# A change to a kernel

A Trainium2 kernel in raw Bass. Each change is traced through the code before it is run; then its result is given, and at the end why.

## The inputs

The reference program's inputs, by name, type and shape:

~~~text
x: float32 [8, 128, 512]
ctx_4096: float32 [8, 128, 512]
pos_BxS2: int32 [8, 128]
mask_BxSxS2_bk0: bool [8, 128, 128]
mask_Bx1x4096_ff1: float32 [8, 1, 512]
mask_BxSxS2_ik0: int32 [8, 128, 128]
L0_xattn_position_bias: float32 [32, 128, 128]
L0_xattn_ln_weight: float32 [512]
L0_xattn_w_q: float32 [4096, 512]
L0_xattn_w_k: float32 [4096, 512]
L0_xattn_w_v: float32 [4096, 512]
L0_xattn_w_out: float32 [512, 4096]
L0_ffn_W_base: float32 [512, 512]
L0_ffn_b_base: float32 [512]
L0_ffn_W_router: float32 [8, 512]
L0_ffn_b_router: float32 [8]
L0_ffn_lora_A: float32 [8, 512, 16]
L0_ffn_lora_B: float32 [8, 16, 512]
L1_xattn_Wq: float32 [64, 128]
L1_xattn_bq: float32 [64]
L1_xattn_Wk: float32 [64, 128]
L1_xattn_bk: float32 [64]
L1_xattn_Wv: float32 [64, 128]
L1_xattn_bv: float32 [64]
L1_xattn_Wo: float32 [128, 64]
L1_xattn_bo: float32 [128]
L1_ffn_weight: int8 [512, 512]
L1_ffn_weight_scales: float16 [512]
L1_ffn_bias: float16 [1, 512]
L2_xattn_Wq: float32 [512, 4096]
L2_xattn_Wk: float32 [512, 1024]
L2_xattn_Wv: float32 [512, 1024]
L2_xattn_Wo: float32 [4096, 512]
L2_ffn_w1: float32 [1376, 512]
L2_ffn_w2: float32 [1376, 512]
L2_ffn_w3: float32 [512, 1376]
L3_xattn_Wq: float32 [512, 4096]
L3_xattn_Wk: float32 [512, 1024]
L3_xattn_Wv: float32 [512, 1024]
L3_xattn_Wo: float32 [4096, 512]
L3_xattn_q_norm_w: float32 [128]
L3_xattn_k_norm_w: float32 [128]
L3_ffn_A_w: float32 [512, 512]
L3_ffn_B_w: float32 [512, 512]
L3_ffn_Wq_w: float32 [16, 512]
L3_ffn_keys: float32 [64, 16]
~~~

## The kernel

This version passes the check below. Parts that the changes do not touch are left out, as marked.

~~~python
import math
from contextlib import ExitStack
import numpy as np
import concourse.bass as bass
from concourse import mybir
F32 = mybir.dt.float32
F32R = mybir.dt.float32r
BF16 = mybir.dt.bfloat16
F16 = mybir.dt.float16
I32 = mybir.dt.int32
I8 = mybir.dt.int8
U8 = mybir.dt.uint8
# ... lines 13 to 196 left out
class Place:
    def __init__(self, g, per, n):
        self.before = g * per + n if n or not isinstance(g, int) else g * per
# ... lines 200 to 204 left out
class Plan:
    def __init__(self, name, hpg, own_kv=False, kvb=1, rope=False, qknorm=False, out_every=2, scale=1.0,
                 whole_scores=True):
        self.name, self.hpg, self.own_kv, self.kvb = name, hpg, own_kv, kvb
        self.rope, self.qknorm, self.out_every, self.scale = rope, qknorm, out_every, scale
        self.whole_scores = whole_scores
        self.groups = H // hpg
        self.kvh = hpg if own_kv else 1
        self.keys = kvb * P
        self.vcols = self.kvh * P
        self.v_per = BANK // self.vcols
        self.v_tiles = NB * kvb // self.v_per
# ... lines 217 to 220 left out
    def k_keys(self):
        if self.qknorm:
            return [("kt", t) for t in range(4)]
        return [("k", h, half) for h in range(self.kvh) for half in range(2)]
    def v_keys(self):
        return [] if self.qknorm else [("v", t) for t in range(self.v_tiles)]
# ... lines 227 to 229 left out
    def in_segment(self, j, last):
        return not (last and j + 2 >= self.hpg), not (last and j == self.hpg - 1), not last and j == self.hpg - 1
    def first_a(self):
        order = []
        for head in (0, 1):
            order += self.q_keys(head) + ([("ss", head)] if self.qknorm else [])
        return order + (self.joint_keys() if self.qknorm else self.k_keys() + self.v_keys())
    def segment_a(self, j, last=False):
# ... lines 238 to 240 left out
        ss = [("ss", j + 2)] if q_next and self.qknorm else []
        if not kv_next:
            return q + ss + out
        if self.qknorm:
            return q + self.joint_keys(ss)[:-1] + out[:2] + self.joint_keys()[-1:] + out[2:]
        return q[:1] + self.k_keys() + q[1:] + out + self.v_keys()
    def a_order(self, last=False):
        return [key for j in range(self.hpg) for key in self.segment_a(j, last)]
# ... lines 249 to 258 left out
    def segment_w(self, j, last=False):
        q = [("q", j + 3)] if not (last and j + 3 >= self.hpg) else []
# ... lines 261 to 264 left out
    def w_order(self, last=False):
        return [w for j in range(self.hpg) for w in self.segment_w(j, last)]
    def all_w(self):
        order = self.first_w()
        for g in range(self.groups):
            for kind, n, *slot in self.w_order(g == self.groups - 1):
                order.append((kind, g + n, *slot) if slot else (kind, g * self.hpg + n))
# ... lines 272 to 287 left out
class Rounding:
# ... lines 289 to 308 left out
    def piece(self, g, n, last):
        before = sum(self.sizes[:n])
        column = g * (self.per_group * NF4_BLOCK) + (self.share.first + before) * NF4_BLOCK
# ... lines 312 to 405 left out
def attention_stage(nc, plan, x, ident, ctx_t, h_t, pieces_in, mask_in=None, bias_in=None, rope_sb=None, kq_norm_in=None,
                    nf4=None, lnw_in=None):
    st = Stage(nc, plan.name)
    hpg, keys, kvh, kvb = plan.hpg, plan.keys, plan.kvh, plan.kvb
    rope, qknorm = plan.rope, plan.qknorm
# ... lines 411 to 415 left out
    if qknorm:
# ... lines 417 to 425 left out
    whole = plan.whole_scores
# ... lines 427 to 429 left out
    v = st.sb("v", [P, 1, NB * kvb, plan.vcols])
# ... lines 431 to 452 left out
    if qknorm:
# ... lines 454 to 472 left out
    (split_done, a_ready, a_hi, a_used, s_ready, shift_ready, exp_done, inv_ready, norm_done,
     t_ready, t_hi, t_used, o_ready, o_hi, o_used, own, pool_set, pool_own) = (st.sem(n) for n in (
         "split_done", "a_ready", "a_hi", "a_used", "s_ready", "shift_ready", "exp_done",
# ... lines 476 to 491 left out
    n_set = 1 + (3 if qknorm else 0)
# ... lines 493 to 510 left out
    with nc.Block() as block:
        @block.sync
        def _(sp):
            norm.on_sync(sp)
            if qknorm:
# ... lines 516 to 519 left out
            def load_piece(place):
                if place.filled:
                    sp.wait_ge(split_done, place.last_but_one)
                sp.dma_start(raw[:, place.slot, :], pieces_in[bass.ds(place.before, 1), :, :].rearrange("o p n -> p (o n)")
# ... lines 524 to 532 left out
            def group(g, last):
                w = Orders(g, last).w
                for j in range(hpg):
                    for key in plan.segment_w(j, last):
                        load_piece(w[key])
                    if biased and plan.in_segment(j, last)[0]:
                        sp.wait_ge(bias_ready, g * hpg + (j + 1))
                        load_bias(g * hpg + (j + 2), j % 2)
            body(sp, group)
        @block.gpsimd
        def _(pool):
            def split_piece(key, place, steps):
                src = raw[:, place.slot, :]
                kind, n = key[0], key[-1]
                dst = {"q": lambda p: wq[:, n % 2, p, :, :], "o": lambda p: wo[:, n % 2, p, :],
                       "k": lambda p: wkv[:, p, :, 0, :] if qknorm else wk[:, n, p, :, :],
                       "v": lambda p: wkv[:, p, :, 1, :] if qknorm else wv[:, p, :, n, :]}[kind]
# ... lines 550 to 587 left out
            if qknorm:
# ... lines 589 to 612 left out
            if qknorm:
# ... lines 614 to 616 left out
            def group(g, last):
                o = Orders(g, last)
                steps = Steps(pool, pool_own, g * n_group_w + n_first_w)
                for j in range(hpg):
# ... lines 621 to 626 left out
                    before = 1 if rope and (j + 1) % plan.out_every == 0 else 0 if rope else 2
                    pieces = plan.segment_w(j, last)
                    for n, key in enumerate(pieces + [None]):
                        if early and n == min(before, len(pieces)):
                            norm_weights((j + 1) % 2, g * hpg + (j + 1))
                        if n == min(before, len(pieces)):
# ... lines 633 to 645 left out
                    if score_next and NS == 4 and not kv_next:
                        norm_weights((j + 1) % 2, g * hpg + (j + 1), (0,))
# ... lines 648 to 650 left out
                    if score_next and not early:
                        norm_weights((j + 1) % 2, g * hpg + (j + 1), halves)
                    if biased and q_next:
                        make_bias(j % 2, g * (hpg // 2) + (j // 2 + 2), (g * hpg + (j + 2)) * NS)
            body(pool, group)
        @block.tensor
        def _(pe):
            def tile_of_a(place):
                if place.filled:
                    pe.wait_ge(a_used, place.last_but_one)
# ... lines 661 to 694 left out
            def values(o):
                for key in plan.v_keys():
                    out = tile_of_a(o.a[key])
                    for i in range(plan.v_per):
                        n = key[1] * plan.v_per + i
                        b, src = n // kvb, (ctx_t, h_t)[n % kvb]
# ... lines 701 to 727 left out
            def weighed(j, head, n):
                col = (j if plan.own_kv else 0) * P
                pe.wait_ge(o_used, head * 2 + (n + 1))
                for t in range(n * NS // 2, (n + 1) * NS // 2):
                    pe.wait_ge(t_used, head * NS + (t + 3))
                    for i in range(bps):
                        b = t * bps + i
                        for s in range(kvb):
                            cols = slice((i * kvb + s) * P, (i * kvb + s + 1) * P)
                            ins = nc.tensor.matmul(pout[:, n, (b % 4) * P:(b % 4 + 1) * P],
                                                   v[:, HI, b * kvb + s, col:col + P], pt[:, t % 2, HI, cols],
                                                   start=s == 0, stop=s == kvb - 1)
# ... lines 740 to 748 left out
            def parts_ready(o, key):
                if rope:
                    pe.wait_ge(rot_lo, o.rot[key].through)
                else:
                    pe.wait_ge(a_used, o.a[key].through)
            norm.on_tensor(pe)
            o = Orders()
            if qknorm:
                pe.wait_ge(pool_set, n_set)
            for head in (0, 1):
# ... lines 759 to 761 left out
                if qknorm:
                    query_squares(o, head, 2 * (head + 1))
            pe.wait_ge(split_done, o.w["k", 0, kvh - 1].through)
            if qknorm:
# ... lines 766 to 777 left out
            def group(g, last):
                o = Orders(g, last)
                for j in range(hpg):
                    head = g * hpg + j
# ... lines 782 to 784 left out
                    kv_head = (j + 1) % hpg if plan.own_kv else 0
# ... lines 786 to 789 left out
                    if j == 0:
                        pe.wait_ge(a_used, g * n_group_a + n_first_a)
# ... lines 792 to 821 left out
                    count = g * (2 * hpg) + (4 + 2 * (j + 1))
                    if qknorm and kv_next:
# ... lines 824 to 834 left out
                    elif qknorm and q_next:
                        query_squares(o, j + 2, count)
                    if out_now:
                        pe.wait_ge(split_done, o.w["o", j].through)
                        pe.wait_ge(o_used, (head + 1) * 2 + 2)
                        if qknorm and kv_next:
# ... lines 841 to 848 left out
                    if kv_next and not qknorm:
# ... lines 850 to 853 left out
        def _(act):
# ... lines 855 to 857 left out
            def query_hi(o, head, half):
# ... lines 859 to 862 left out
                if qknorm:
# ... lines 864 to 870 left out
            def keys_hi(o, side=None):
                for key in plan.k_keys():
                    if side:
                        side("keys", hpg - 1, len(plan.k_keys()))
# ... lines 875 to 886 left out
            def values_hi(o, side=None):
                for key in plan.v_keys():
                    if side:
                        side("values", hpg - 1, len(plan.v_keys()))
# ... lines 891 to 915 left out
            if qknorm:
# ... lines 917 to 923 left out
            if qknorm:
# ... lines 925 to 930 left out
            def group(g, last):
                o = Orders(g, last)
                side = side_steps(act, "scalar", g, last)
                for j in range(hpg):
                    head = g * hpg + j
# ... lines 936 to 967 left out
                    weighed_hi(j, head, 0)
                    weighed_hi(j, head, 1)
                    if q_next and rope and not kv_next:
                        query_hi(o, j + 2, 0)
                    if kv_next:
                        keys_hi(o, side)
                    side("queries_1", j)
                    if q_next:
                        query_hi(o, j + 2, 1)
                    if kv_next:
                        side("exps", j)
                        exps((j + 1) % 2, head + 1, (0, 1))
                    if (j + 1) % plan.out_every == 0:
                        for _ in range(4):
                            side("outputs", j, 4)
                    if kv_next:
                        values_hi(o, side)
                if rounding and last:
                    side("rest", 0)
                    rounding.finish(act)
            body(act, group)
        @block.vector
        def _(dve):
            def whole_used(o, key):
                dve.wait_ge(a_hi, o.hi[key].through)
                dve.sem_inc(a_used, 1)
            def lo(o, key, dst, hi_part, scale=None):
                dve.wait_ge(a_hi, o.hi[key].through)
                src = pa[:, o.a[key].slot, :]
                if scale is None:
                    nc.vector.tensor_tensor(dst, src, hi_part.bitcast(F32), ALU.subtract).then_inc(a_used, 1)
                else:
                    nc.vector.scalar_tensor_tensor(dst, src, scale, hi_part.bitcast(F32), ALU.mult,
                                                   ALU.subtract).then_inc(a_used, 1)
            def rotate(o, key):
                half = key[2]
                tile, cols = half + (2 if key[0] == "k" else 0), slice(half * BANK, (half + 1) * BANK)
                src = pa[:, o.a[key].slot, :]
                dve.wait_ge(a_ready, o.a[key].through)
                parts = o.rot[key[0], key[1], 0].before
                if not isinstance(parts, int) or parts:
                    dve.wait_ge(rot_lo, parts)
                nc.vector.tensor_tensor(rot[:, tile, 0, :], src, cos[:, cols], ALU.mult)
                nc.vector.tensor_tensor(rot[0:64, tile, 1, :], src[64:128, :], sin[0:64, cols], ALU.mult)
                ins = nc.vector.tensor_tensor(rot[64:128, tile, 1, :], src[0:64, :], sin[64:128, cols], ALU.mult)
                ins.then_inc(rot_ready, 1)
                dve.wait_ge(rot_ready, o.rot[key].through)
                dve.sem_inc(a_used, 1)
            def rotated_lo(o, key, dst, hi_part):
                tile = key[2] + (2 if key[0] == "k" else 0)
                dve.wait_ge(rot_hi, o.rot[key].through)
                if whole:
                    dve.sem_inc(rot_lo, 1)
                    return
                nc.vector.tensor_tensor(dst, rot[:, tile, 0, :], hi_part.bitcast(F32), ALU.subtract).then_inc(rot_lo, 1)
            def query_lo(o, head, half):
                if rope:
                    rotate(o, ("q", head, half))
                elif whole:
                    whole_used(o, ("q", head, half))
                else:
                    cols = slice(half * BANK, (half + 1) * BANK)
                    lo(o, ("q", head, half), qt[:, head % 2, LO, cols], qt[:, head % 2, HI, cols])
            def rotated_query_lo(o, head, half):
                cols = slice(half * BANK, (half + 1) * BANK)
                rotated_lo(o, ("q", head, half), qt[:, head % 2, score_parts - 1, cols], qt[:, head % 2, HI, cols])
            def keys_lo(o, side=None):
                if rope:
                    for key in plan.k_keys():
                        rotate(o, key)
                for key in plan.k_keys():
                    if side:
                        side("keys", hpg - 1, len(plan.k_keys()))
                    cols = slice(key[2] * BANK, (key[2] + 1) * BANK)
                    if whole and not rope:
                        whole_used(o, key)
                    else:
                        (rotated_lo if rope else lo)(o, key, kt[:, key[1], score_parts - 1, cols], kt[:, key[1], HI, cols])
            def joint_lo(o, key, steps):
                n = key[1]
                if key[0] == "kt":
                    cols = slice(n * BANK, (n + 1) * BANK)
                    if whole:
                        whole_used(o, key)
                    else:
                        lo(o, key, kt[:, 0, LO, cols], kt[:, 0, HI, cols], kw[:, :])
                    return
                dve.wait_ge(a_hi, o.hi[key].through)
                steps.mark(nc.vector.reduce_sum(kss[:, n // 2, n % 2 * 2:n % 2 * 2 + 2], k2[:, n % 2], AX.X))
                steps.wait()
                dve.sem_inc(a_used, 1)
                if n % 2 == 1:
                    t = n // 2
                    nc.vector.tensor_scalar(kms[:, t, :], kss[:, t, :], 1.0 / P, 1e-6, ALU.mult, ALU.add).then_inc(ms_ready, 1)
            def norm_keys(o, t):
                dve.wait_ge(rs_ready, o.ms["kn", t].through)
                nc.vector.tensor_tensor(kn[:, t % 2, :, :], kn[:, t % 2, :, :],
                                        krs[:, t, :, None].broadcast_to([P, 4, P]), ALU.mult).then_inc(kn_ready, 1)
            def values_lo(o, side=None):
                for key in plan.v_keys():
                    if side:
                        side("values", hpg - 1, len(plan.v_keys()))
                    whole_used(o, key)
            def shifts(slot, head, tiles, steps):
                if not masked:
                    for t in tiles:
                        bs = slice(t * bps, (t + 1) * bps)
                        dve.wait_ge(s_ready, head * NS + (t + 1))
                        steps.mark(nc.vector.reduce_max(top[:, slot, bs], pscore[:, t % 2, :].rearrange("p (b k) -> p b k", k=keys), AX.X))
                        steps.wait()
                        nc.vector.scalar_tensor_tensor(shift[:, slot, bs], top[:, slot, bs], -1.0, qsc[:, slot, bs],
                                                       ALU.mult, ALU.mult).then_inc(shift_ready, 1)
                    return
                if biased:
                    dve.wait_ge(bias_ready, head + 1)
                for t in range(NS):
                    bs = slice(t * bps, (t + 1) * bps)
                    dve.wait_ge(s_ready, head * NS + (t + 1))
                    add = bias[:, bs, :] if biased else neg[:, bs, :]
                    nc.vector.tensor_tensor(prob[:, slot, bs, :], pscore[:, t % 2, :].rearrange("p (b k) -> p b k", k=keys),
                                            add, ALU.add).then_inc(s_used, 1)
                dve.wait_ge(s_used, head * NS + NS)
                steps.mark(nc.vector.reduce_max(top[:, slot, :], prob[:, slot, :, :], AX.X))
                steps.wait()
                if biased:
                    steps.mark(nc.vector.tensor_scalar(valid[:, slot, :], top[:, slot, :], NEG / 2, None, ALU.is_gt))
                nc.vector.tensor_scalar(shift[:, slot, :], top[:, slot, :], -plan.scale, None, ALU.mult).then_inc(shift_ready, 1)
            def inverse(slot, head, steps, halves=(0, 1)):
                if NS == 4:
                    for half in halves:
                        bs = slice(half * 4, half * 4 + 4)
                        dve.wait_ge(exp_done, head * NS + 2 * (half + 1))
                        nc.vector.reciprocal(inv[:, slot, bs], total[:, slot, bs]).then_inc(inv_ready, 1)
                    return
                dve.wait_ge(exp_done, head + 1)
                if not biased:
                    nc.vector.reciprocal(inv[:, slot, :], total[:, slot, :]).then_inc(inv_ready, 1)
                    return
                steps.mark(nc.vector.reciprocal(inv[:, slot, :], total[:, slot, :]))
                steps.wait()
                nc.vector.tensor_tensor(inv[:, slot, :], inv[:, slot, :], valid[:, slot, :], ALU.mult).then_inc(inv_ready, 1)
            def weight_lo(head, t):
                dve.wait_ge(t_hi, head * NS + (t + 1))
                dve.sem_inc(t_used, 1)
            def weighed_lo(j, head, n):
                dve.wait_ge(o_hi, head * 2 + (n + 1))
                cols = slice(n * BANK, (n + 1) * BANK)
                nc.vector.tensor_tensor(ot[:, j % plan.out_every, LO, cols], pout[:, n, :],
                                        ot[:, j % plan.out_every, HI, cols].bitcast(F32),
                                        ALU.subtract).then_inc(o_used, 1)
            def add_output(o, j, batches):
                for b in batches:
                    dve.wait_ge(a_ready, o.a["o", j, b].through)
                    nc.vector.tensor_tensor(x[:, b, :], pa[:, o.a["o", j, b].slot, :], x[:, b, :],
                                            ALU.add).then_inc(a_used, 1)
            def query_scale(o, head):
                key = ("ss", head)
                dve.wait_ge(a_ready, o.a[key].through)
                nc.vector.tensor_scalar(qms[:, head % 2, :], pa[:, o.a[key].slot, 0:NB], P * 1e-6, None, ALU.add
                                        ).then_inc(ms_ready, 1)
                dve.wait_ge(ms_ready, o.ms[key].through)
                dve.sem_inc(a_used, 1)
            NORMED_AFTER = {("kv", 2): 0, ("kv", 4): 1, ("kv", 6): 2, ("kt", 2): 3}
            norm.on_vector(dve)
            dve.sem_inc(t_used, 2)
            dve.sem_inc(o_used, 2)
            if rounding:
                rounding.set_up_on_vector(dve)
            if masked or qknorm:
# ... lines 1137 to 1139 left out
            for head in (0, 1):
# ... lines 1141 to 1144 left out
                if qknorm:
                    query_scale(o, head)
            if qknorm:
# ... lines 1148 to 1158 left out
            own_group = hpg * ((3 if biased else 1) if masked else NS) + (8 if qknorm else 0)
            def group(g, last):
# ... lines 1161 to 1163 left out
                for j in range(hpg):
                    head = g * hpg + j
# ... lines 1166 to 1172 left out
                    if score_next and qknorm:
# ... lines 1174 to 1226 left out
                    if out_now:
                        dve.wait_ge(a_used, o.a["o", j, 0].before)
# ... lines 1229 to 1250 left out
            dve.wait_ge(a_used, (NG - 1) * n_group_a + n_first_a + len(plan.a_order(True)))
# ... lines 1252 to 2201 left out
                nc.scalar.activation(s[:, b, :], s[:, b, :], ACT.Exp, bias=shift[:, b:b + 1]).then_inc(exp_done, 1)
            for b in range(NB):
                act.wait_ge(tr_ready, b + 1)
                if b >= 2:
                    act.wait_ge(o_ready, b - 1)
                nc.scalar.activation(zt[:, b % 2, HI, :, :].rearrange("p c t -> p (c t)"), ptr[:, b % 2, :],
                                     ACT.Copy).then_inc(tr_hi, 1)
        @block.vector
        def _(dve):
            norm.on_vector(dve)
            steps = Steps(dve, own)
            dve.wait_ge(small_loaded, 32)
            steps.mark(nc.vector.tensor_copy(router[:, HI, :, :], raw_r[:, :, :]))
            steps.mark(nc.vector.tensor_copy(keys[:, HI, :], raw_k[:, :]))
            steps.wait()
            nc.vector.tensor_tensor(router[:, LO, :, :], raw_r[:, :, :], router[:, HI, :, :].bitcast(F32),
                                    ALU.subtract).then_inc(small_split, 1)
            nc.vector.tensor_tensor(keys[:, LO, :], raw_k[:, :], keys[:, HI, :].bitcast(F32), ALU.subtract).then_inc(small_split, 1)
            for half in range(2):
                dve.wait_ge(q_hi, half + 1)
                cols = slice(half * BANK, (half + 1) * BANK)
                nc.vector.tensor_tensor(q[:, LO, cols], pq[0:RD3, :], q[:, HI, cols].bitcast(F32), ALU.subtract).then_inc(q_lo, 1)
            dve.wait_ge(s_ready, 1)
            steps.mark(nc.vector.tensor_copy(s[:, :, :].rearrange("p b e -> p (b e)"), ps_[:, :]))
            steps.wait()
            for b in range(NB):
                steps.mark(nc.vector.max(best[:, b, 0:8], s[:, b, :]))
            steps.wait()
            for b in range(NB):
                steps.mark(nc.vector.match_replace(left[:, b, :], best[:, b, 0:8], s[:, b, :], TAKEN))
            steps.mark(nc.vector.tensor_scalar(shift[:, :], best[:, :, 0], -1.0, None, ALU.mult))
            steps.wait()
            for b in range(NB):
                steps.mark(nc.vector.max(best[:, b, 8:16], left[:, b, :]))
            steps.wait()
            for b in range(NB):
                steps.mark(nc.vector.match_replace(left2[:, b, :], best[:, b, 8:16], left[:, b, :], TAKEN))
            steps.wait()
            steps.mark(nc.vector.tensor_scalar(left[:, :, :], left2[:, :, :], TAKEN, None, ALU.is_equal))
            steps.wait()
            dve.sem_inc(shift_ready, 1)
            dve.wait_ge(exp_done, NB)
            steps.mark(nc.vector.tensor_tensor(s[:, :, :], s[:, :, :], left[:, :, :], ALU.mult))
            steps.wait()
            steps.mark(nc.vector.reduce_sum(total[:, :], s[:, :, :], AX.X))
            steps.wait()
            steps.mark(nc.vector.tensor_scalar(total[:, :], total[:, :], 0.5, None, ALU.mult))
            steps.wait()
            steps.mark(nc.vector.reciprocal(inv[:, :], total[:, :]))
            steps.wait()
            steps.mark(nc.vector.tensor_tensor(s[:, :, :], s[:, :, :], inv[:, :, None].broadcast_to([P, NB, E3]), ALU.mult))
            steps.wait()
            def gated(b):
                dve.wait_ge(z_ready, b + 1)
                if b >= 2:
                    dve.wait_ge(tr_ready, b - 1)
                nc.vector.tensor_tensor(zg[:, b % 2, :].rearrange("p (e r) -> p e r", r=R3),
                                        pz[:, b % 2, :].rearrange("p (e r) -> p e r", r=R3),
                                        s[:, b, :, None].broadcast_to([P, E3, R3]), ALU.mult).then_inc(z_used, 1)
            gated(0)
            gated(1)
            for b in range(NB):
                dve.wait_ge(tr_hi, b + 1)
                nc.vector.tensor_tensor(zt[:, b % 2, LO, :, :].rearrange("p c t -> p (c t)"), ptr[:, b % 2, :],
                                        zt[:, b % 2, HI, :, :].rearrange("p c t -> p (c t)").bitcast(F32),
                                        ALU.subtract).then_inc(tr_used, 1)
                if b + 2 < NB:
                    gated(b + 2)
                dve.wait_ge(o_ready, b + 1)
                nc.vector.tensor_tensor(x[:, b, :], po[:, b % 2, :], x[:, b, :], ALU.add).then_inc(x_done, 1)
            dve.wait_ge(x_done, NB)
    st.close()
def store_stage(nc, x, out):
    st = Stage(nc, "store")
    stored = st.sem("stored")
    with nc.Block() as block:
        @block.sync
        def _(sp):
            sp.dma_start(out.rearrange("b t d -> t b d"), x[:, :, :]).then_inc(stored, 16)
            sp.wait_ge(stored, 16)
# ... lines 2282 to 2288 stand in the diff
    out = []
    for key in plan.all_w():
        kind, n = key[0], key[1]
        if kind == "q":
            out.append(columns(wq_t, n % H))
        elif kind == "o":
            out.append(wo_t[n * P:(n + 1) * P, :])
        else:
            out.append(columns(wk_t if kind == "k" else wv_t, n * plan.kvh + key[2]))
    return np.stack(out)
def rope_tables():
    inv_freq = (1.0 / np.float32(10000.0) ** (np.arange(0, P, 2, dtype=np.float32) / np.float32(P))).astype(np.float32)
    freqs = np.arange(MAX_POS, dtype=np.float32)[:, None] * inv_freq[None, :]
    both = np.concatenate([freqs, freqs], axis=1)
    sin = np.sin(both)
    sin[:, :P // 2] *= -1
    return np.stack([np.cos(both), sin]).astype(np.float32)
def program(nc, ins, out):
    rounded = nc.dram_tensor("nf4_rounded", (P, NF4_BLOCKS * NF4_BLOCK), F32, kind="Internal").ap()
    rounded_rows = rounded.rearrange("p n -> (p n)").rearrange("(r c) -> r c", c=D)
    with ExitStack() as ctx:
        def sb(name, shape, dt=F32):
            return ctx.enter_context(nc.sbuf_tensor(name, shape, dt))
        x = sb("x", [P, NB, D])
        ident = sb("ident", [P, P])
        ctx_t = sb("ctx_t", [P, 2, DC, NT], F32R)
        load_stage(nc, x, ident, ctx_t, ins["x"], ins["ident"], ins["ctxt"])
        with nc.sbuf_tensor("h_t0", [P, 2, DC, NT], F32R) as h_t:
            attention_stage(nc, PLAN0, x, ident, ctx_t, h_t, ins["a0_w"], ins["mask_bool"], ins["pos_bias"],
                            nf4=(ins["nf4"], rounded, SHARE0), lnw_in=ins["ln_w"])
            ffn0_stage(nc, x, ident, h_t, ins["w_base"], ins["f0_side"], ins["lora_b"], ins["b_base"], ins["b_router"])
        with nc.sbuf_tensor("h_nat", [P, NB, D], F32) as h:
            norm_natural_stage(nc, "n2", x, h)
            patch_attention_stage(nc, x, h, ident, ins["ctx"], ins["mask_f"], ins["a1_wqk"], ins["a1_wv"], ins["a1_wo"],
                                  ins["a1_bqk"], ins["a1_flag"], ins["a1_bv"], ins["a1_bo"])
            norm_natural_stage(nc, "n3", x, h)
            with nc.sbuf_tensor("ident_bf", [P, P], BF16) as ident_bf:
                made = Stage(nc, "ib")
                done = made.sem("done")
                with nc.Block() as block:
                    @block.vector
                    def _(dve):
                        nc.vector.tensor_copy(ident_bf[:, :], ident[:, :]).then_inc(done, 1)
                        dve.wait_ge(done, 1)
                made.close()
                ffn1_stage(nc, x, h, ident_bf, ins["f1_w"], ins["f1_scale"], ins["f1_bias"])
        with nc.sbuf_tensor("h_t1", [P, 2, DC, NT], F32R) as h_t:
            with nc.sbuf_tensor("cos", [P, NT], F32) as cos, nc.sbuf_tensor("sin", [P, NT], F32) as sin:
                rope_stage(nc, cos, sin, ins["pos"], ins["iota"], ins["rope"])
                attention_stage(nc, PLAN2, x, ident, ctx_t, h_t, ins["a2_w"], ins["mask_i"], rope_sb=(cos, sin),
                                nf4=(ins["nf4"], rounded, SHARE2))
            ffn2_stage(nc, x, ident, h_t, rounded_rows)
            attention_stage(nc, PLAN3, x, ident, ctx_t, h_t, ins["a3_w"], kq_norm_in=ins["a3_norm"])
            ffn3_stage(nc, x, ident, h_t, ins["f3_a"], ins["f3_b"], ins["f3_router"], ins["f3_keys"])
        store_stage(nc, x, out)
def host_layout(i):
    c = np.ascontiguousarray
    def spread(w):
        out = np.zeros((w.shape[1], 2, 4, ROWS), w.dtype)
        out[:, :, :, :DH] = w.T.reshape(w.shape[1], 2, 4, DH)
        return out.reshape(w.shape[1], 2 * P)
    flag = np.zeros((4, ROWS), np.float32)
    flag[:, DH] = 1
    bqk = np.concatenate([spread(i["L1_xattn_bq"][:, None]), spread(i["L1_xattn_bk"][:, None])], 1)
    nf4 = np.concatenate([i[f"L2_ffn_w{n}"].reshape(-1) for n in (1, 2, 3)]).reshape(P, -1)
    lora_a = i["L0_ffn_lora_A"].transpose(1, 0, 2).reshape(D, E0 * R0)
    return {
        "x": i["x"], "ctx": i["ctx_4096"], "ctxt": c(i["ctx_4096"].reshape(NT, D).T), "ident": np.eye(P, dtype=np.float32),
        "mask_bool": c(i["mask_BxSxS2_bk0"]).view(np.int32), "mask_i": i["mask_BxSxS2_ik0"],
        "mask_f": c(i["mask_Bx1x4096_ff1"].reshape(NB, D)), "pos": i["pos_BxS2"],
        "pos_bias": i["L0_xattn_position_bias"], "ln_w": c(i["L0_xattn_ln_weight"].reshape(DC, P).T),
        "a0_w": pieces(PLAN0, i["L0_xattn_w_q"].T, i["L0_xattn_w_k"].T, i["L0_xattn_w_v"].T, i["L0_xattn_w_out"].T),
        "w_base": c(i["L0_ffn_W_base"].T), "f0_side": np.concatenate([lora_a, i["L0_ffn_W_router"].T], 1),
        "lora_b": c(i["L0_ffn_lora_B"].reshape(E0 * R0, D)), "b_base": i["L0_ffn_b_base"], "b_router": i["L0_ffn_b_router"],
        "a1_wqk": np.concatenate([spread(i["L1_xattn_Wq"]), spread(i["L1_xattn_Wk"])], 1),
        "a1_wv": c(i["L1_xattn_Wv"].T), "a1_wo": c(i["L1_xattn_Wo"].T), "a1_bqk": c(bqk.reshape(4, P).T),
        "a1_flag": c(flag.reshape(P, 1)), "a1_bv": i["L1_xattn_bv"], "a1_bo": i["L1_xattn_bo"],
        "f1_w": c(i["L1_ffn_weight"].T).view(np.int32), "f1_scale": i["L1_ffn_weight_scales"], "f1_bias": i["L1_ffn_bias"],
        "iota": c(np.arange(MAX_POS, dtype=np.float32).reshape(DC, P).T), "rope": rope_tables(),
        "a2_w": pieces(PLAN2, i["L2_xattn_Wq"], i["L2_xattn_Wk"], i["L2_xattn_Wv"], i["L2_xattn_Wo"]),
        "nf4": np.pad(nf4, ((0, 0), (0, SHARE2.sizes[0] * NF4_BLOCK))),
        "a3_w": pieces(PLAN3, i["L3_xattn_Wq"], i["L3_xattn_Wk"], i["L3_xattn_Wv"], i["L3_xattn_Wo"]),
# ... lines 2371 to 2385 left out
~~~

## The check

Each version is built for the chip and then run in the instruction-level simulator with its race detector on. The run must end, and the outputs must be finite and agree with the reference within bounds. A version can fail by a data race, a semaphore race, a deadlock, NaN or inf, wrong values, a read of memory that it has not written, or a refusal by the build. The simulator fills memory that was never written with NaN and refuses most reads of bytes that still belong to an earlier tile.

## Change 1, to the kernel above

~~~diff
--- before.py
+++ after.py
@@ -2282,7 +2282,7 @@
     st.close()
 PLAN0 = Plan("a0", hpg=2, own_kv=True)
 PLAN2 = Plan("a2", hpg=4, rope=True)
-PLAN3 = Plan("a3", hpg=4, kvb=2, qknorm=True, whole_scores=False)
+PLAN3 = Plan("a3", hpg=4, kvb=2, qknorm=True)
 def pieces(plan, wq_t, wk_t, wv_t, wo_t):
     def columns(w, n):
         return w[:, n * P:(n + 1) * P].reshape(DC, P, P).transpose(1, 0, 2).reshape(P, D)
~~~

### Trace

1. The diff has one hunk. `PLAN3` loses `whole_scores=False`, so the default `whole_scores=True` holds. In stage "a3" `whole = plan.whole_scores` becomes True. Touched are `kt` and `qt`, the PSUM tiles `pa`, the semaphores `a_hi` and `a_used`, and the number of score matmul passes. No host tensor, key order or `Place` changes in the printed lines.

2. Queries. `query_lo` with `rope` False and `whole` True takes `whole_used(o, ("q", head, half))`: `dve.wait_ge(a_hi, o.hi[key].through)` and `dve.sem_inc(a_used, 1)`. Before, `lo` waited for the same `a_hi` value and added one to `a_used` with its subtract. The count per key stays at one. For heads 0 and 1 that is four increments, plus one for each `("ss", head)`, as before. A middle trip and the last trip (where `in_segment` drops the queries) keep the same total, so the last wait `(NG - 1) * n_group_a + n_first_a + len(plan.a_order(True))` is still met.

3. Keys. `joint_lo` for `("kt", n)`, n = 0..3, has its own branch: `if whole: whole_used(o, key)`, then `return`. One increment again, four per group. Is the key norm weight lost, since `lo` received `kw[:, :]` as scale? `lo` computes `src * kw - hi_part`, which is a residual only if HI already holds the weighted and rounded key. The weight is therefore in HI, and LO held only the rounding residual. The ACT line that writes it is left out.

4. Are LO bytes read without being written? The allocations and the score matmuls are left out. The printed use `kt[:, key[1], score_parts - 1, cols]` shows the part count follows a variable, and PLAN0 and PLAN2 already run with `whole` True. A tensor with one part would make an index of LO go out of range, but the only printed non-rope LO uses, in `query_lo` and `joint_lo`, sit in the branches that are now skipped. Nothing printed reaches a missing part.

5. Does `sem_inc` release a `pa` slot too early for its own key? It waits for `a_hi`, which ACT raises on its copy, and DVE no longer reads the tile. For qknorm, ACT also makes squares in left-out lines; the old `lo` waited for no more than that `a_hi` either, though its own duration gave some slack. No printed line opens a gap there.

6. Can `sem_inc` overtake an earlier engine increment of `a_used`? A sequencer instruction waits only for dispatch, as the Trainium skill says on PSUM under engine and sequencer instructions. In `segment_a` with `kv_next` the order after the queries is `joint_keys(ss)[:-1] + out[:2] + joint_keys()[-1:] + out[2:]`. If the last joint key is a "kt", its `sem_inc` follows `add_output` for batch 1, whose `.then_inc(a_used, 1)` may still be pending. The wait on `a_hi` for that key follows the matmuls of its tile, and those wait through `tile_of_a` for `last_but_one`, which is output 0 with two slots. That alone would not cover output 1. The next output tile could then see the count early. Whether a wait stands between them lies in lines 1229 to 1250, left out; the printed `dve.wait_ge(a_used, o.a["o", j, 0].before)` drains only what precedes output 0. This remains a risk and no shown failure.

7. The same question elsewhere: a "kv" key does `steps.mark`, `steps.wait()` and then `sem_inc`, so earlier DVE work has ended. `query_scale` waits for `ms_ready` from its own `tensor_scalar` before its `sem_inc`. With strict FIFO on VectorE that also covers older ops. Queries come after `shifts`, if the left-out order matches PLAN0, and `shifts` holds a `steps.wait()` per tile.

8. Values. Scores now come from the HI parts alone. The `v` and `pt` operands of `weighed` are HI only already. Normalised queries and keys keep the scores moderate: `qms` is the sum of squares plus `P * 1e-6`. The risk lies behind this stage: ffn3 picks the best 16 with `nc.vector.max` and `match_replace`, and a near tie could flip. PLAN0 and PLAN2 feed the same path with whole scores.

9. Weighing: counts agree, each whole branch exists, and no missing LO read is visible. The riskiest new access is the reuse of a `pa` slot after `whole_used`, closed for its own tile by `dve.wait_ge(a_hi, o.hi[key].through)`. The remaining doubts are the accuracy margin after the top-16 choice, ranked first, and the overtaking of step 6. The forecast is a pass with moderate confidence.

Verdict before the run: it passes the check (chance of passing: 60 in 100).

### Result

The version failed with a semaphore race.

~~~text
SemaphoreRace: DVE (I-14150) increments semaphore 110:a3_a_used from 51 to 52 and is not ordered after PE (I-12594)'s wait for it >= 51, which can be met by DVE (I-14146) (incremented it to 51) and also by this update: on hardware the wait may pass after either.
~~~

## Trying a fix

Step 6 found it. With 49 places before output 0, output 1's subtractless add, I-14146, makes 51; the last joint key's `dve.sem_inc(a_used, 1)`, I-14150, makes 52. PE's wait for 51 in `tile_of_a` guards output 1's slot. Every `whole_used` needs earlier increments drained.

~~~diff
--- before.py
+++ after.py
@@ -990,4 +990,7 @@
         def _(dve):
             def whole_used(o, key):
+                used = o.a[key].before
+                if not isinstance(used, int) or used:
+                    dve.wait_ge(a_used, used)
                 dve.wait_ge(a_hi, o.hi[key].through)
                 dve.sem_inc(a_used, 1)
~~~

The wait for `o.a[key].before` orders each `whole_used` increment after all earlier ones, so 52 follows 51. It cannot deadlock if DVE handles tiles in the order of `o.a`, which the two slots already demand. The helper also serves PLAN0 and PLAN2, where a differing order would now hang. What remains is a fault hidden behind this one, such as ACT still reading `pa` for squares, or accuracy lost before the top-16 choice. Chance of passing: 70 in 100.

The patched version passed the check.

The run confirms that the wait removes the reported race and that no `whole_used` caller hangs; it was not run on a chip. The patch cures the fault but orders more than needed. "Every `whole_used` needs earlier increments drained" is too wide: PLAN0 and PLAN2 call it and passed without the wait. The 49, and that the last joint key is a "kt", rest on the left-out `joint_keys`. Given up is some freedom of DVE to run ahead.

## Why change 1 failed

An increment that a wait did not count but that could meet it in place of a counted one is safe only when ordered after that wait or after the increments it counted. The bare `sem_inc` was neither: the Trainium skill's page on PSUM has the sequencer wait for dispatch, not completion. Before the change, `lo` attached its increment to a subtract behind the add on the in-order VectorE queue. A chip could be harmed, with PE overwriting or colliding with a tile still being read (not run).

The trace in hindsight. Step 6 had the deciding order and then set it aside as "no shown failure", because a wait might stand in left-out lines. The printed lines already pointed to the fault, though the call sites are left out: `joint_lo` goes straight to `whole_used`, whose one wait is on `a_hi`. The nearby `o.a["o", j, 0].before` covers nothing from output 0 on, as the step itself noted.

Step 5 asked only about the tile's own slot, where its answer holds. Step 9 forecast a pass, which was wrong, and ranked an accuracy doubt first, though step 8 offered no bound for it. The patched version keeps `whole_scores=True` and passes, so the values are within the check's bounds there. The counts of steps 2 and 3 stand.

To carry over. When an engine instruction carrying `then_inc` is replaced by a bare `sem_inc` on the same semaphore, look at the engine increments before it on that queue that may still be pending. For each wait that counts one of them but not the bare increment, and that the bare increment could meet in its place, the bare increment must come after the counted increments have landed, or after that wait has passed.
